# A change to a kernel

A Trainium2 kernel in raw Bass. Each change is traced through the code before it is run; then its result is given, and at the end why.

## The inputs

From the reference program:

~~~python
kernel_name = 'mk_adaln_attn_ffn_d2_seqx_r8_2a09cc'
~~~

The reference program's inputs, by name, type and shape:

~~~text
x: float32 [32, 32, 256]
itok_B_1_198: int32 [32]
itok_B_0_7: int32 [32]
cond_1: float32 [32, 1]
itok_Bx257_0_4111: int32 [32, 257]
itok_B_37_3939: int32 [32]
L0_cond_weights: float32 [200, 32, 32]
L0_attn_ln_g: float32 [256]
L0_attn_ln_b: float32 [256]
L0_attn_Wq: float32 [256, 256]
L0_attn_bq: float32 [256]
L0_attn_Wk: float32 [256, 256]
L0_attn_bk: float32 [256]
L0_attn_Wv: float32 [256, 256]
L0_attn_bv: float32 [256]
L0_attn_Wo: float32 [256, 256]
L0_attn_bo: float32 [256]
L0_cond2_Wg: float32 [256, 1024]
L0_cond2_Wu: float32 [256, 1024]
L0_cond2_Wd: float32 [1024, 256]
L0_cond2_Ag: float32 [8, 256, 16]
L0_cond2_Bg: float32 [8, 16, 1024]
L0_cond2_Au: float32 [8, 256, 16]
L0_cond2_Bu: float32 [8, 16, 1024]
L0_cond2_Ad: float32 [8, 1024, 16]
L0_cond2_Bd: float32 [8, 16, 256]
L0_ffn_w_gate: float32 [1024, 256]
L0_ffn_w_up: float32 [1024, 256]
L0_ffn_w_down: float32 [256, 1024]
L1_cond_Wq: float32 [256, 256]
L1_cond_Wk: float32 [256, 256]
L1_cond_Wv: float32 [256, 256]
L1_cond_Wo: float32 [256, 256]
L1_attn_Wq: float32 [256, 256]
L1_attn_Wk: float32 [256, 256]
L1_attn_Wv: float32 [256, 256]
L1_attn_Wo: float32 [256, 256]
L1_attn_bank_weights: float32 [16, 4]
L1_attn_memories: float32 [4, 16, 16, 16]
L1_attn_memory_norms: float32 [4, 16, 16]
L1_cond2_Wq: float32 [256, 256]
L1_cond2_Wk: float32 [128, 256]
L1_cond2_Wv: float32 [128, 256]
L1_cond2_Wo: float32 [256, 256]
L1_cond2_q_norm_scale: float32 [32]
L1_cond2_k_norm_scale: float32 [32]
L1_cond2_k_blocks: float32 [4112, 4, 16, 32]
L1_cond2_v_blocks: float32 [4112, 4, 16, 32]
L1_ffn_Wr: float32 [16, 256]
L1_ffn_bias: float32 [16]
L1_ffn_Wg: float32 [16, 256, 128]
L1_ffn_Wu: float32 [16, 256, 128]
L1_ffn_Wd: float32 [16, 128, 256]
L1_ffn_sWg: float32 [256, 128]
L1_ffn_sWu: float32 [256, 128]
L1_ffn_sWd: float32 [128, 256]
~~~

## The kernel

This version passes the check below. Parts that the changes do not touch are left out, as marked.

~~~python
import itertools
from contextlib import ExitStack
import numpy as np
import concourse.bass as bass
from concourse import mybir
F32 = mybir.dt.float32
F32R = mybir.dt.float32r
I32 = mybir.dt.int32
U32 = mybir.dt.uint32
ALU = mybir.AluOpType
ACT = mybir.ActivationFunctionType
AXX = mybir.AxisListType.X
# ... lines 13 to 16 left out
NT = T // P
HALF = T // 2
NH, HD = 16, 16
HID = 1024
NAD, RANK = 8, 16
NBANK = 4
# ... lines 23 to 30 left out
NOVER = 15
N_TILE = 16 + NOVER
# ... lines 33 to 36 left out
EARLY = ("ident", "ln_g", "ln_b", "adapter", "temp", "parity", "bq", "bk", "bo", "bk_parity")
# ... lines 38 to 41 left out
def constants():
    p = np.arange(P)
    c = {}
    c["ident"] = np.eye(P, dtype=np.float32)
# ... lines 46 to 82 left out
def layout(i):
# ... lines 84 to 88 left out
    small = dict(constants())
    small["ln_g"], small["ln_b"] = chunks(i["L0_attn_ln_g"][:, None]), chunks(i["L0_attn_ln_b"][:, None])
    for n in ("bq", "bk", "bo"):
        small[n] = chunks(i["L0_attn_" + n][:, None])
    split = np.zeros((P, KC, 2), np.float32)
    for a in range(2):
        pick = np.arange(P) // HD % 2 == a
        split[pick, :, a] = small["bk"][pick]
    small["bk_parity"] = split.reshape(P, KC * 2)
    small["bv"] = rows(i["L0_attn_bv"])
    small["temp"] = np.repeat(i["cond_1"].reshape(B // 4, 4), 32, axis=1).T
    small["qscale"], small["kscale"] = rows(i["L1_cond2_q_norm_scale"]), rows(i["L1_cond2_k_norm_scale"])
    small["rbias"] = rows(i["L1_ffn_bias"])
    bw = i["L1_attn_bank_weights"]
    small["bw_all"] = np.tile(np.repeat(bw, NBANK, axis=0), (2, 1))
    small["bw_own"] = np.tile(bw.reshape(-1, 1), (2, 1))
    nrm = i["L1_attn_memory_norms"]
    small["norm_all"] = np.tile(nrm.reshape(NBANK, -1), (2 * NH, 1))
    at, cols = {}, []
    n = 0
    for k in itertools.chain(EARLY, [k for k in small if k not in EARLY]):
        v = small[k]
# ... lines 111 to 113 left out
    f["small"] = np.concatenate(cols, axis=1)
# ... lines 115 to 160 left out
def program(nc, small_at, x_tok_d, x_feat_d, mix_table, small_d, ints_d, wA_d, wB_d, wF_d, wG_d, wL_d, wP_d,
            cache, wR_d, wE_d, out):
    new_kv = nc.dram_tensor("new_kv", [T, 2 * P], F32).ap()
    sorted_d = nc.dram_tensor("sorted", [N_TILE * P, ROW], F32).ap()
    chosen_d = nc.dram_tensor("chosen", [2 * T, D], F32).ap()
    MOE_COLS = (NE + 1) * MOE_W
    with ExitStack() as ctx:
        sems = {}
        def sem(name):
            if name not in sems:
                sems[name] = ctx.enter_context(nc.semaphore(name))
            return sems[name]
        def sb(name, cols, dt=F32):
            return ctx.enter_context(nc.sbuf_tensor(name, [P, cols], dt))
        small = sb("small", small_d.shape[1])
# ... lines 176 to 181 left out
        wpage = wbig[:, MOE_COLS:MOE_COLS + wP_d.shape[1]]
# ... lines 183 to 187 left out
        ps = ctx.enter_context(nc.psum_tensor("ps", [P, 8, 512], F32))
        def const(name):
            a, b = small_at[name]
            return small[:, a:b]
        def cut(t, at, n):
            return t[:, at:at + n]
        ident = const("ident")
# ... lines 195 to 263 left out
        class Attention:
# ... lines 265 to 275 left out
            def tensor(self, pe):
                s, inp = self.s, self.inp
                def project(w, q, bank, done):
                    for c in range(KC):
                        for k in range(KC):
                            mm = nc.tensor.matmul(ps[:, bank, c * D:(c + 1) * D], w[:, k, c * P:(c + 1) * P],
# ... lines 282 to 918 left out
        N_PREP = sum(1 for _ in prep_steps(None))
        N_SPREAD = 8 + NU + 9 + 9 + 4
        UNITS = 2 * HID // P
        def prep_schedule(first, later):
            counts, room, n = [], first, 0
            for k, (size, _) in enumerate(prep_steps(None)):
# ... lines 925 to 934 left out
        def prep_run(dve):
            steps = prep_steps(dve)
            done = [0]
            def run(n):
                for _ in range(n):
                    _, step = next(steps)
# ... lines 941 to 1140 left out
            exponent(1)
            for k in range(3):
                keep_repeat(1, k)
            keep_memories(0)
            for k in range(3, 8):
                keep_repeat(1, k)
            keep_memories(1)
        qmask = cut(work, 0, 8192).rearrange("p (b g h t) -> p b g h t", b=B, g=GRP, h=2)
        newkv = cut(work, 8192, 2048).rearrange("p (g f) -> p g f", g=NT)
        kTs = [cut(work, a, 640).rearrange("p (b j) -> p b j", b=4) for a in (10240, 8192)]
        kv = cut(wbig, 0, NGT * 256).rearrange("p (i f) -> p i f", i=NGT)
        raw_k = cut(wmid, 5120, 1024).rearrange("p (g k f) -> p g k f", g=NT, k=GRP)
        sqr_k = cut(wmid, 1024, 1024).rearrange("p (g k f) -> p g k f", g=NT, k=GRP)
        qtok = cut(wmid, 3072, 2048).rearrange("p (g f) -> p g f", g=NT)
        raw_q = cut(work, 0, 2048).rearrange("p (g k f) -> p g k f", g=NT, k=8)
        sqr_q = cut(work, 2048, 2048).rearrange("p (g k f) -> p g k f", g=NT, k=8)
        turns_q = cut(work, 4096, 2048).rearrange("p (m g k f) -> p m g k f", m=4, g=4, k=8)
        turns_k = cut(work, 6144, 1024).rearrange("p (m g k f) -> p m g k f", m=4, g=4, k=GRP)
        tables = cut(wmid, 0, 1024).rearrange("p (u m g f) -> p u m g f", u=2, m=4, g=NT)
        pT = cut(wmid, 0, 1024).rearrange("p (b a q) -> p b a q", b=4, a=2)
        plast = cut(wmid, 1024, 256).rearrange("p (a b j) -> p a b j", a=2, b=4)
        plastT = cut(wmid, 1280, 512).rearrange("p (r a q) -> p r a q", r=2, a=2)
        vlast = cut(wmid, 1792, 1024).rearrange("p (r b f) -> p r b f", r=2, b=4)
        pex = cut(wmid, 5120, 960).rearrange("p (r a j) -> p r a j", r=3, a=2)
        page_free = MOE_COLS + wP_d.shape[1]
        masks = split_buf("masks", wbig_at, page_free, B // 4 * NKEY).rearrange("p (q j) -> p q j", q=B // 4)
        token_r = split_buf("token_rows", wbig_at, page_free + B // 4 * NKEY, P)
        assert page_free + B // 4 * NKEY + P <= wbig.shape[1]
        pst = small_buf(B * 6).rearrange("p (b x) -> p b x", b=B)
        oT = cut(wmid, 3072, 2048).rearrange("p (h t) -> p h t", h=2)
        cT = cut(work, 0, 2048).rearrange("p (c t) -> p c t", c=KC)
        page_w = cut(wpage, 0, 1024).rearrange("p (c o) -> p c o", c=KC)
        page_wo = cut(wpage, 1024, KC * (D + NE)).rearrange("p (c o) -> p c o", c=KC)
        wo_turned = cut(wmid, 2048, 512).rearrange("p (c k) -> p c k", c=KC)
        LOGIT_BANK = 6
        gsc = small_buf(KC * PHD).rearrange("p (a f) -> p a f", a=2)
        KIND = dict(q=(0, 8, raw_q, sqr_q, turns_q), k=(1, GRP, raw_k, sqr_k, turns_k))
        KV_AT, Q_AT = 0, 4
        def half_of(name, n):
            u, heads, raw, sqr, turns = KIND[name]
            g = slice(4 * n, 4 * n + 4)
            ms = rms[:, 0:64] if name == "q" else rms[:, 64:96]
            ms = ms.rearrange("p (g k) -> p g k", g=NT)[:, g, :]
            if name == "q":
                o = qtok[:, g, :].rearrange("p g (k f) -> p g k f", k=8)
            else:
                o = newkv[:, g, 0:P].rearrange("p g (k f) -> p g k f", k=GRP)
            return heads, raw[:, g], sqr[:, g], turns, ms, o, tables[:, u, :, g, :]
        def make_tables(dve):
            nc.vector.tensor_scalar(gsc[:, 0, :], const("qscale"), 1.0, None, ALU.add).then_inc(sem("page_table"), 1)
            nc.vector.tensor_scalar(gsc[:, 1, :], const("kscale"), 1.0, None, ALU.add).then_inc(sem("page_table"), 1)
            dve.wait_ge(sem("page_table"), 2)
            dve.wait_ge(sem("rope_ready"), 2)
            for u in (1, 0):
                for m, (w, at) in enumerate(((cosb, 0), (sinb, 16), (cosb, 16), (sinb, 0))):
                    nc.vector.tensor_tensor(tables[:, u, m], w, gsc[:, u:u + 1, at:at + 16].to_broadcast([P, NT, 16]),
                                            ALU.mult).then_inc(sem("page_table"), 1)
        def make_masks(dve):
            for q in range(B // 4):
                nc.vector.scalar_tensor_tensor(masks[:, q, :], const("jstep"), thr[:, q:q + 1], const("band"),
                                               ALU.subtract, ALU.min).then_inc(sem("page_table"), 1)
        def rotate(dve, name, n):
            heads, raw, sqr, turns, ms, o, tab = half_of(name, n)
            tt, i = nc.vector.tensor_tensor, n + (0 if name == "k" else 2)
            at = 7 * i
            dve.wait_ge(sem("page_raw"), i + 1)
            dve.wait_ge(sem("page_table"), 10 if name == "q" else 6)
            if n:
                dve.wait_ge(sem("page_rope"), at - 1)
            for m, f in enumerate((0, 16, 16, 0)):
                tt(turns[:, m], raw[:, :, :, f:f + 16], tab[:, m].unsqueeze(2).to_broadcast([P, 4, heads, 16]), ALU.mult)\
                    .then_inc(sem("page_rope"), 1)
            dve.wait_ge(sem("page_sqr"), i + 1)
            nc.vector.tensor_reduce(ms, sqr, AXX, ALU.add).then_inc(sem("page_ms"), 1)
            dve.wait_ge(sem("page_ms"), 2 * i + 1)
            nc.vector.tensor_scalar(ms, ms, 1.0 / PHD, 1e-6, ALU.mult, ALU.add).then_inc(sem("page_ms"), 1)
            dve.wait_ge(sem("page_rope"), at + 4)
            tt(o[:, :, :, 0:16], turns[:, 0], turns[:, 1], ALU.subtract).then_inc(sem("page_rope"), 1)
            tt(o[:, :, :, 16:32], turns[:, 2], turns[:, 3], ALU.add).then_inc(sem("page_rope"), 1)
            dve.wait_ge(sem("page_sqrt"), i + 1)
# ... lines 1221 to 1226 stand in the diff
                for g in range(NT):
                    if at == KV_AT and g % 4 == 0:
                        pe.wait_ge(sem("lin_out"), 2 + g // 2)
                    for k in range(KC):
                        mm = nc.tensor.matmul(ps[:, at + g // 2, (g % 2) * D:(g % 2 + 1) * D], xT[:, k, g * P:(g + 1) * P],
# ... lines 1232 to 1242 stand in the diff
                    mm = nc.tensor.matmul(ps[:, 5, k * NE:(k + 1) * NE], wo_turned[:, c, k * P:(k + 1) * P],
                                          wrt[:, c * NE:(c + 1) * NE], start=(c == 0), stop=(c == KC - 1))
            mm.then_inc(sem("fold_done"), 1)
            for n in range(2):
                pe.wait_ge(sem("page_rot"), n + 3)
                pe.wait_ge(sem("page_v_raw"), 2)
                for hh in range(2):
                    for g in range(4 * n, 4 * n + 4):
# ... lines 1251 to 1256 stand in the diff
            def keys(q4):
                pe.wait_ge(sem(f"overlay{q4 % 4}"), 16 * 5 * (q4 // 4 + 1))
                if q4:
                    pe.wait_ge(sem("page_kT"), 2 * q4)
                for j in range(4):
                    nc.tensor.transpose(ps[:, 0, j * P:(j + 1) * P], kv[:, 4 * q4 + j, 0:P], ident)
                nc.tensor.transpose(ps[:, 1, 0:P], kv[:, B + q4, 0:P], ident).then_inc(sem("page_k"), 1)
            def scores(b):
                pe.wait_ge(sem("page_kT"), 2 * (b // 4) + 2)
                if b >= 2:
                    pe.wait_ge(sem("page_exp"), 2 * b - 2)
                j = slice(32 * (b % 4), 32 * (b % 4) + 32)
                nc.tensor.matmul(ps[:, 2 + b % 2, 0:2 * NKEY].rearrange("p (a j) -> p a j", a=2), token_r[j, :],
                                 masks[j, b // 4, :].unsqueeze(1).to_broadcast([32, 2, NKEY]), start=True, stop=False)
                for a in range(2):
                    mm = nc.tensor.matmul(ps[:, 2 + b % 2, a * NKEY:(a + 1) * NKEY],
                                          qmask[:, b, 2 * a:2 * a + 2, :, :].rearrange("p g h t -> p (g h t)"),
                                          kTs[b // 4 % 2][:, b % 4, :], start=False, stop=(a == 1))
                mm.then_inc(sem("page_scores"), 1)
            def turn(b):
                pe.wait_ge(sem("page_norm"), 2 * (b + 1))
                if b >= 2:
                    pe.wait_ge(sem("page_pT"), b - 1)
                for a in range(2):
                    tr = nc.tensor.transpose(ps[:, 4 + b % 2, a * P:(a + 1) * P], pex[:, b % 3, a, 0:P], ident)
                tr.then_inc(sem("page_turned"), 1)
            def turn_last(q4):
                if q4:
                    pe.wait_ge(sem("page_lT"), q4)
                for a in range(2):
                    tr = nc.tensor.transpose(ps[:, 6, a * P:(a + 1) * P],
                                             plast[:, a, :, :].rearrange("p b j -> p (b j)"), ident)
                tr.then_inc(sem("page_lturned"), 1)
            def values(q4):
                pe.wait_ge(sem("page_lT"), q4 + 1)
                pe.wait_ge(sem("page_pT"), 4 * q4 + 4)
                pe.wait_ge(sem("page_vlast"), q4 + 1)
                if q4:
                    pe.wait_ge(sem("page_o"), q4)
                for j in range(4):
                    for last in (True, False):
                        for g in range(GRP):
                            o = ps[32 * g:32 * g + 32, 7, 64 * j:64 * j + 64]
                            q = slice((g % 2) * 64, (g % 2) * 64 + 64)
                            v = slice(32 * g, 32 * g + 32)
                            if last:
                                nc.tensor.matmul(o, vlast[:, q4 % 2, j, v], plastT[:, q4 % 2, g // 2, q],
                                                 start=True, stop=False)
                            else:
                                mm = nc.tensor.matmul(o, kv[:, 4 * q4 + j, P:2 * P][:, v], pT[:, j, g // 2, q],
                                                      start=False, stop=True)
                mm.then_inc(sem("page_pv"), 1)
            def logits(q4):
                pe.wait_ge(sem("page_o"), q4 + 1)
                for k in range(KC):
                    mm = nc.tensor.matmul(ps[:, LOGIT_BANK, D + q4 * NE:D + (q4 + 1) * NE], oT[:, k, q4 * P:(q4 + 1) * P],
                                          page_wo[:, k, D:D + NE], start=(k == 0), stop=(k == KC - 1))
                mm.then_inc(sem("route_logit"), 1)
            pe.wait_ge(sem("fold_kept"), 2)
            keys(0)
            scores(0)
# ... lines 1318 to 1323 stand in the diff
                    keys(b // 4 + 1)
                if b >= 4 and b % 4 == 0:
                    turn_last(b // 4 - 1)
                if b >= 4 and b % 4 == 1:
                    values(b // 4 - 1)
                if b >= 4 and b % 4 == 3:
                    logits(b // 4 - 1)
            logits(B // 4 - 1)
        def page_vector(dve):
            tt = nc.vector.tensor_tensor
            for name in ("k", "q"):
                for n in range(2):
                    rotate(dve, name, n)
            for n in range(2):
                dve.wait_ge(sem("page_qt"), 2 * n + 1)
                for g in range(GRP):
                    nc.vector.tensor_scalar(qmask[:, 16 * n:16 * n + 16, g, 0, :],
                                            ps[:, n, :].rearrange("p (b t) -> p b t", t=S),
                                            const("quad16")[:, g:g + 1], None, ALU.mult).then_inc(sem("page_qm"), 1)
            def before(b):
                dve.wait_ge(sem("page_scores"), b + 1)
                nc.vector.tensor_reduce(pst[:, b, 0:2], ps[:, 2 + b % 2, 0:2 * NKEY].rearrange("p (a j) -> p a j", a=2),
                                        AXX, ALU.max, negate=True).then_inc(sem("page_max"), 1)
            def after(b):
                dve.wait_ge(sem("page_exp"), 2 * b + 2)
                nc.vector.reciprocal(pst[:, b, 4:6], pst[:, b, 2:4]).then_inc(sem("page_rec"), 1)
                dve.wait_ge(sem("page_rec"), b + 1)
                r = pst[:, b, 4:6].unsqueeze(2)
                if b % 4 == 0 and b:
                    dve.wait_ge(sem("page_lturned"), b // 4)
                x = pex[:, b % 3]
                tt(plast[:, :, b % 4, :], x[:, :, P:NKEY], r.to_broadcast([P, 2, S]), ALU.mult).then_inc(sem("page_norm"), 1)
                tt(x[:, :, 0:P], x[:, :, 0:P], r.to_broadcast([P, 2, P]), ALU.mult).then_inc(sem("page_norm"), 1)
            def keep(b):
                dve.wait_ge(sem("page_turned"), b + 1)
                if b % 4 == 0 and b:
                    dve.wait_ge(sem("page_pv"), b // 4)
                nc.vector.tensor_copy(pT[:, b % 4], ps[:, 4 + b % 2, 0:2 * P].rearrange("p (a q) -> p a q", a=2))\
                    .then_inc(sem("page_pT"), 1)
            for b in range(B + 2):
                if b < B:
                    before(b)
                if 1 <= b <= B:
                    after(b - 1)
                if b >= 2:
                    keep(b - 2)
        def page_scalar(act):
            def copies(name, n, bank, off):
                heads, raw, sqr, _, _, _, _ = half_of(name, n)
                got = ps[:, bank + 2 * n:bank + 2 * n + 2, :].rearrange("p b (g x) -> p (b g) x", g=2)
                i = n + (0 if name == "k" else 2)
                nc.scalar.activation(raw.rearrange("p g k f -> p g (k f)"), got[:, :, 0:heads * PHD],
                                     ACT.Copy).then_inc(sem("page_raw"), 1)
                act.wait_ge(sem("page_raw"), i + 1)
                nc.scalar.activation(sqr.rearrange("p g k f -> p (g k f)"), raw.rearrange("p g k f -> p (g k f)"),
                                     ACT.Square).then_inc(sem("page_sqr"), 1)
                if name == "k":
                    nc.scalar.activation(newkv[:, 4 * n:4 * n + 4, P:2 * P], got[:, :, P:2 * P],
                                         ACT.Copy).then_inc(sem("page_v_raw"), 1)
            def root(name, n):
                ms = half_of(name, n)[4]
                act.wait_ge(sem("page_ms"), 2 * (n + (0 if name == "k" else 2)) + 2)
                nc.scalar.activation(ms, ms, ACT.Sqrt).then_inc(sem("page_sqrt"), 1)
            act.wait_ge(sem("sorted_blank"), 16)
            for n in range(2):
                act.wait_ge(sem("page_proj"), n + 1)
                copies("k", n, KV_AT, 0)
                root("k", n)
            for n in range(2):
                act.wait_ge(sem("page_proj"), n + 3)
                copies("q", n, Q_AT, 0)
            root("q", 0)
            act.wait_ge(sem("fold_turned"), 1)
            nc.scalar.activation(wo_turned.rearrange("p c k -> p (c k)"), ps[:, 4, :], ACT.Copy).then_inc(sem("fold_kept"), 1)
            act.wait_ge(sem("fold_done"), 1)
            nc.scalar.activation(page_wo[:, :, D:D + NE], ps[:, 5, 0:KC * NE].rearrange("p (k e) -> p k e", k=KC), ACT.Copy)\
                .then_inc(sem("fold_kept"), 1)
            root("q", 1)
            act.wait_ge(sem("page_rot"), 4)
            for n in range(2):
# ... lines 1404 to 1458 left out
        def after(n, t=work, top=[r0 + 704]):
            top[0] += n
            return cut(t, top[0] - n, n)
        both, place, own = [after(P).rearrange("p (g e) -> p g e", g=NT) for _ in range(3)]
        before = after(P)
        placef = after(2 * NT).rearrange("p (c g) -> p c g", c=2)
        ebase, dbase, n128, tiles, ahead, delta = [after(NE) for _ in range(6)]
# ... lines 1466 to 1468 left out
        x_tile = cut(wbig, 0, N_TILE * ROW).rearrange("p (t f) -> p t f", t=N_TILE)
# ... lines 1470 to 1479 left out
        runs = [after((4 + NT) * NE).rearrange("p (g e) -> p g e", e=NE) for _ in range(2)]
# ... lines 1481 to 1562 left out
            assert step[0] == ROUTE_PICKED
            link(tt(runs[0][:, 4:4 + NT, :], wgt, oh, ALU.add))
            link(tt(runs[1][:, 4:4 + NT, :], runs[0][:, 4:4 + NT, :], runs[0][:, 3:3 + NT, :], ALU.add))
            link(tt(runs[0][:, 4:4 + NT, :], runs[1][:, 4:4 + NT, :], runs[1][:, 2:2 + NT, :], ALU.add))
            step_done(tt(runs[1][:, 4:4 + NT, :], runs[0][:, 4:4 + NT, :], runs[0][:, 0:NT, :], ALU.add))
            assert step[0] == ROUTE_UPTO
            dve.wait_ge(sem("route_exp"), 2)
            link(nc.vector.tensor_reduce(rst[:, :, 2], prb, AXX, ALU.add))
            link(nc.vector.scalar_tensor_tensor(rst[:, :, 3], rst[:, :, 2], 1e-9, rst[:, :, 0], ALU.mult, ALU.add))
            link(tt(rst[:, :, 3], rst[:, :, 3], rst[:, :, 1], ALU.add))
            link(nc.vector.reciprocal(rst[:, :, 4], rst[:, :, 3]))
            for c in range(2):
                step_done(tt(rows_of[c][:, :, D], rst[:, :, c], rst[:, :, 4], ALU.mult))
            dve.wait_ge(sem("route_rank"), 1)
            rank = ps[:, 2, P:2 * P].rearrange("p (g e) -> p g e", g=NT)
            over_experts = lambda a: a.unsqueeze(1).to_broadcast([P, NT, NE])
            step_done(ts(own, rank, float(P), None, ALU.is_ge))
            step_done(tt(place, rank, over_experts(ebase), ALU.add))
            link(ts(n128, ps[:, 2, 2 * P:2 * P + NE], 1.0 / P, None, ALU.mult))
            link(tt(steps7, n128.unsqueeze(2).to_broadcast([P, NE, 7]), e16[:, 1:8].unsqueeze(1).to_broadcast([P, NE, 7]),
                    ALU.is_gt))
            link(nc.vector.tensor_reduce(tiles, steps7, AXX, ALU.add))
            link(tt(pairs_lt, pairs_lt, tiles.unsqueeze(1).to_broadcast([P, NE, NE]), ALU.mult))
            link(nc.vector.tensor_reduce(ahead, pairs_lt, AXX, ALU.add))
            link(nc.vector.scalar_tensor_tensor(delta, ahead, float(P), dbase, ALU.mult, ALU.add))
            link(tt(own, own, over_experts(delta), ALU.mult))
            link(tt(place, place, own, ALU.add))
            for c, pick in enumerate((oh, wgt)):
                link(tt(own, place, pick, ALU.mult))
                link(nc.vector.tensor_reduce(placef[:, c], own, AXX, ALU.add))
                nc.vector.tensor_copy(placei[:, c], placef[:, c]).then_inc(sem("route_place"), 1)
            state["route_step"] = step[0]
            for n in range(2):
                for c in range(KC):
                    dve.wait_ge(sem("page_wo"), 2 * n + c + 1)
                    nc.vector.tensor_copy(cT[:, c, n * HALF:(n + 1) * HALF], ps[:, WO_BANK[n][c], :]).then_inc(sem("page_out"), 1)
        def over_vector(dve):
            tt, ts = nc.vector.tensor_tensor, nc.vector.tensor_scalar
            step = [state["route_step"]]
            def link(ins):
                ins.then_inc(sem("route_step"), 1)
                step[0] += 1
                dve.wait_ge(sem("route_step"), step[0])
            by_tile = lambda a: a.unsqueeze(1).to_broadcast([P, NOVER, NE])
            number = const("e16")[:, 0:NOVER].unsqueeze(2).to_broadcast([P, NOVER, NE])
            link(tt(upto, ahead, tiles, ALU.add))
            link(tt(over_oh, by_tile(ahead), number, ALU.is_le))
            link(tt(over_b, by_tile(upto), number, ALU.is_le))
            link(tt(over_oh, over_oh, over_b, ALU.subtract))
            link(tt(over_t, over_oh, by_tile(const("e16")), ALU.mult))
            link(nc.vector.tensor_reduce(jw, over_t, AXX, ALU.add))
            link(ts(jw, jw, float(P), const("slot_at"), ALU.mult, ALU.add))
            nc.vector.tensor_copy(over_w, jw).then_inc(sem("route_place"), 1)
        def tile_x(t):
            return x_tile[:, t, :]
        def tile_w(t):
            return w_low[:, t, :] if t < LOW else w_high[:, t - LOW, :] if t < NE else w_over[t - NE]
        def experts_tensor(pe):
            def turn(t):
                pe.wait_ge(sem(f"x_read{0 if t < 4 else 1 if t < NE else 2}"), 16)
                if t >= 2:
                    pe.wait_ge(sem("tile_x"), t - 1)
                for k in range(KC):
                    tr = nc.tensor.transpose(ps[:, 6 + t % 2, k * P:(k + 1) * P], tile_x(t)[:, k * P:(k + 1) * P], ident)
                tr.then_inc(sem("tile_turned"), 1)
            def gate_up(t):
                pe.wait_ge(sem("tile_x"), t + 1)
                if t >= NE:
                    pe.wait_ge(sem(f"w_over{(t - NE) % 3}"), 16 * ((t - NE) // 3 + 1))
                if t >= 2:
                    pe.wait_ge(sem("tile_h"), t - 1)
                for m in range(2):
                    for k in range(KC):
                        mm = nc.tensor.matmul(ps[:, t % 2, m * P:(m + 1) * P], tile_w(t)[:, (2 * m + k) * P:(2 * m + k + 1) * P],
                                              x_turned[:, t % 2, k * P:(k + 1) * P], start=(k == 0), stop=(k == KC - 1))
                mm.then_inc(sem("tile_gu"), 1)
            def down(t):
                pe.wait_ge(sem("tile_h"), t + 1)
                if t >= 2:
                    pe.wait_ge(sem("tile_y"), t - 1)
                nc.tensor.matmul(ps[:, 4 + t % 2, 0:D], unit_h[:, t % 2, :], tile_w(t)[:, 2 * D:3 * D], start=True, stop=True)\
                    .then_inc(sem("tile_down"), 1)
# ... lines 1645 to 1650 stand in the diff
                if 1 <= t <= N_TILE:
# ... lines 1652 to 1657 stand in the diff
                for k in range(KC):
                    for c in range(2):
                        mm = nc.tensor.matmul(ps[:, 2 * (g // 2) + k, (g % 2) * P:(g % 2 + 1) * P],
                                              chosen[:, g, c, k * P:(k + 1) * P], ident, start=(c == 0), stop=(c == 1))
                if g % 2 == 1:
                    mm.then_inc(sem("chosen_sum"), 1)
        def experts_vector(dve):
            def keep_x(t):
                dve.wait_ge(sem("tile_turned"), t + 1)
                if t >= 2:
                    dve.wait_ge(sem("tile_gu"), t - 1)
                nc.vector.tensor_copy(x_turned[:, t % 2, :], ps[:, 6 + t % 2, 0:D]).then_inc(sem("tile_x"), 1)
            def hidden(t):
                dve.wait_ge(sem("tile_act"), t + 1)
                if t >= 2:
                    dve.wait_ge(sem("tile_down"), t - 1)
                nc.vector.tensor_tensor(unit_h[:, t % 2, :], ps[:, t % 2, P:2 * P], unit[:, t % 2, :], ALU.mult)\
                    .then_inc(sem("tile_h"), 1)
            for t in range(N_TILE + 1):
                if t < N_TILE:
                    keep_x(t)
                if t >= 1:
                    hidden(t - 1)
            for q in range(4):
                dve.wait_ge(sem("chosen_sum"), q + 1)
                for k in range(KC):
                    to = xT[:, k, q * D:(q + 1) * D]
                    nc.vector.tensor_tensor(to, ps[:, 2 * q + k, 0:D], to, ALU.add)\
                        .then_inc(sem("ffn_out"), 1)
        def experts_scalar(act):
            for t in range(N_TILE + 1):
                if t < N_TILE:
                    act.wait_ge(sem("tile_gu"), t + 1)
                    if t >= 2:
                        act.wait_ge(sem("tile_h"), t - 1)
                    nc.scalar.activation(unit[:, t % 2, :], ps[:, t % 2, 0:P], ACT.Silu).then_inc(sem("tile_act"), 1)
                if t >= 1:
                    u = t - 1
                    act.wait_ge(sem("tile_down"), u + 1)
                    if u == 0:
                        act.wait_ge(sem("sent"), 16 * 2 * NT)
                    if u >= 8 and u % 4 == 0:
                        act.wait_ge(sem(f"y_sent{u // 4 % 2}"), 64 * (u // 8))
                    nc.scalar.activation(y_tile[:, u % 8, :], ps[:, 4 + u % 2, 0:D], ACT.Copy, scale=tile_x(u)[:, D:D + 1])\
                        .then_inc(sem("tile_y"), 1)
        def experts_gpsimd(pool):
            send = nc.gpsimd.indirect_dma_start
            by = lambda rows: bass.IndirectOffsetOnAxis(ap=rows.bitcast(U32), axis=0)
            pool.wait_ge(sem("sorted_blank"), 16)
            for c in range(2):
                pool.wait_ge(sem("route_place"), c + 1)
                for g in range(NT):
                    if g % 2 == 0:
                        pool.wait_ge(sem("rows_kept"), g + c + 1)
                    send(sorted_d, by(placei[:, c, g:g + 1]), rows_of[c][:, g, :], None).then_inc(sem("sent"), 16)
            for t in range(N_TILE):
                pool.wait_ge(sem("tile_y"), t + 1)
                send(chosen_d, by(tile_x(t)[:, D + 1:ROW]), y_tile[:, t % 8, :], None, bounds_check=2 * T - 1, oob_is_err=False)\
                    .then_inc(sem(f"y_sent{t // 4 % 2}"), 16)
        def route_scalar(act):
            act.wait_ge(sem("route_step"), ROUTE_SHIFTED)
            nc.scalar.activation(prb, prb, ACT.Exp).then_inc(sem("route_exp"), 1)
            nc.scalar.activation(rst[:, :, 0:2], rst[:, :, 0:2], ACT.Exp).then_inc(sem("route_exp"), 1)
            for b in range(4):
                act.wait_ge(sem("rows_made"), b + 1)
                for c in range(2):
                    nc.scalar.activation(rows_of[c][:, 2 * b:2 * b + 2, 0:D],
                                         ps[:, ROW_BANK[b], :].rearrange("p (g f) -> p g f", g=2), ACT.Copy)\
                        .then_inc(sem("rows_kept"), 1)
        att_a = Attention(xnT, 0, ("mix_out", 0), ("ld_wA", 16), True, xT)
        att_b = Attention(xT, 2048, ("ffn_out", 4), ("ld_late", 48), False, yT)
        att_b.beside_tensor = lambda pe, c: lin_query(pe, 0, c)
        att_b.beside_vector = lin_first_vector
        att_b.beside_scalar = lin_first_scalar
        def weights(base, *shapes):
            got = []
            for k, n in shapes:
                got.append(cut(wbig, base, k * n).rearrange("p (k n) -> p k n", k=k))
                base += k * n
            return got
# ... lines 1738 to 1749 left out
        def prep_tensor(pe, i):
# ... lines 1751 to 1753 left out
            nc.tensor.transpose(ps[:, 3, 0:B], krow[:, 0:P], ident[0:B, 0:B])
# ... lines 1755 to 1783 left out
        def _(sp):
            sp.dma_start(ints[:, :], ints_d).then_inc(sem("ld_ints"), 16)
            sp.dma_start(x_tok.rearrange("p g f -> p (g f)"), x_tok_d).then_inc(sem("ld_x_tok"), 16)
            sp.dma_start(small[:, 0:n_early], small_d[:, 0:n_early]).then_inc(sem("ld_early"), 16)
# ... lines 1788 to 1791 left out
            sp.dma_start(small[:, n_early:], small_d[:, n_early:]).then_inc(sem("ld_small"), 16)
# ... lines 1793 to 1805 left out
            sp.dma_start(sorted_d.rearrange("(t p) f -> p t f", p=P),
                         blank.unsqueeze(1).to_broadcast([P, N_TILE, ROW])).then_inc(sem("sorted_blank"), 16)
            sp.wait_ge(sem("ffn_out"), 8)
            sp.dma_start(wpage, wP_d).then_inc(sem("ld_wP"), 16)
# ... lines 1810 to 1814 left out
            for n in range(2):
                sp.wait_ge(sem("page_rot"), n + 1)
                sp.wait_ge(sem("page_v_raw"), n + 1)
                sp.dma_start(new_kv[n * HALF:(n + 1) * HALF, :].rearrange("(g p) f -> p g f", p=P),
                             newkv[:, 4 * n:4 * n + 4, :]).then_inc(sem("page_new"), 16)
            sp.wait_ge(sem("sent"), 16 * 2 * NT)
            sp.wait_ge(sem("ffn_up_done"), moe.count("up_done", 2))
            for n, t in enumerate((slice(0, 4), slice(4, NE), slice(NE, N_TILE))):
# ... lines 1823 to 1843 left out
        def _(pool):
# ... lines 1845 to 1881 left out
        def _(act):
# ... lines 1883 to 1902 left out
        def _(dve):
# ... lines 1904 to 1958 left out
        def _(pe):
# ... lines 1960 to 1967 left out
            def mix_turn(h):
                for c in range(KC):
                    for g in range(4 * h, 4 * h + 4):
                        pe.wait_ge(sem("mix_norm"), g + 1)
                        tr = nc.tensor.transpose(ps[:, 4 + 2 * c + h, (g % 4) * P:(g % 4 + 1) * P],
                                                 xn_tok[:, g, c * P:(c + 1) * P], ident)
# ... lines 1974 to 1990 left out
def kernel(**inputs):
# ... lines 1992 to 1996 left out
    for name in ("x_tok", "x_feat", "mix_table", "small", "ints", "wA", "wB", "wF", "wG", "wL", "wP", "cache", "wR", "wE"):
# ... lines 1998 to 2004 left out
~~~

## The check

Each version is built for the chip and then run in the instruction-level simulator with its race detector on. The run must end, and the outputs must be finite and agree with the reference within bounds. A version can fail by a data race, a semaphore race, a deadlock, NaN or inf, wrong values, a read of memory that it has not written, or a refusal by the build. The simulator fills memory that was never written with NaN and refuses most reads of bytes that still belong to an earlier tile. The race detector takes semaphore waits and drains, with what follows from them, as order. Queue order serves between TensorE's matmuls and transposes, except in the row-tile case below; on another engine it does not order a compute instruction's write after an earlier compute instruction's read, whatever the distance. It also counts as data races, when nothing orders them, two engines on one PSUM bank and 32-partition quadrant, reads included; two matmuls from different row tiles of one tiling mode into one bank and quadrant; and two Pool instructions in which different Q7 cores both read or both write the same 16 partitions, the cores being counted from each operand's start partition. A wait on an engine's compute instruction covers its earlier compute instructions. Most reads of SBUF or PSUM bytes last written under another tensor's name are refused, padding included.

## Change 1, to the kernel above

~~~diff
--- before.py
+++ after.py
@@ -1221,6 +1221,9 @@
             nc.vector.reciprocal(ms, ms).then_inc(sem("page_rope"), 1)
             dve.wait_ge(sem("page_rope"), at + 7)
             tt(o, o, ms.unsqueeze(3).to_broadcast([P, 4, heads, PHD]), ALU.mult).then_inc(sem("page_rot"), 1)
+        def unread(n, bank):
+            for _ in range(n):
+                nc.tensor.matmul(ps[:, bank, :], ident, wpage[:, 0:512], start=True, stop=True)
         def page_tensor(pe):
             pe.wait_ge(sem("ld_wP"), 16)
             for at, cols in ((KV_AT, slice(2 * P, 4 * P)), (Q_AT, slice(0, 2 * P))):
@@ -1232,11 +1235,14 @@
                                               page_w[:, k, cols], start=(k == 0), stop=(k == KC - 1))
                     if g % 4 == 3:
                         mm.then_inc(sem("page_proj"), 1)
+            pe.wait_ge(sem("page_v_raw"), 2)
+            unread(2, 3)
             pe.wait_ge(sem("page_raw"), 4)
             for c in range(KC):
                 for k in range(KC):
                     tr = nc.tensor.transpose(ps[:, 4, c * D + k * P:c * D + (k + 1) * P], page_wo[:, k, c * P:(c + 1) * P], ident)
             tr.then_inc(sem("fold_turned"), 1)
+            unread(2, 3)
             pe.wait_ge(sem("fold_kept"), 1)
             for k in range(KC):
                 for c in range(KC):
@@ -1251,6 +1257,9 @@
                         tr = nc.tensor.transpose(ps[:, 2 * hh + n, (g % 4) * P:(g % 4 + 1) * P],
                                                  qtok[:, g, hh * P:(hh + 1) * P], ident)
                     tr.then_inc(sem("page_qt"), 1)
+                if n == 0:
+                    unread(9, 3)
+            unread(8, 7)
             pe.wait_ge(sem("page_qm"), 16)
             pe.wait_ge(sem("page_table"), 10 + B // 4)
             pe.wait_ge(sem("page_token"), 1)
@@ -1318,6 +1327,8 @@
             for b in range(B + 2):
                 if b + 1 < B:
                     scores(b + 1)
+                if b == 0:
+                    unread(2, 7)
                 if 1 <= b <= B:
                     turn(b - 1)
                 if b % 4 == 1 and b // 4 + 1 < B // 4:
@@ -1645,6 +1656,10 @@
             pe.wait_ge(sem("ffn_h_ready"), moe.count("h_ready", 2))
             pe.wait_ge(sem("ffn_out"), moe.count("out", 4))
             pe.wait_ge(sem("ld_wE_low"), 16)
+            for n in range(9, 2 * NT + 1):
+                pe.wait_ge(sem("sent"), 16 * n)
+                unread(2, 0)
+            unread(7, 0)
             for t in range(N_TILE + 2):
                 if t < N_TILE:
                     turn(t)
@@ -1652,6 +1667,8 @@
                     gate_up(t - 1)
                 if t >= 2:
                     down(t - 2)
+            pe.wait_ge(sem("tile_h"), N_TILE)
+            unread(15, 0)
             for g in range(NT):
                 if g % 2 == 0:
                     pe.wait_ge(sem(f"chosen{g // 2}"), 32)
~~~

### Trace

1. The diff, hunk by hunk.
 - Hunk 1 adds `unread(n, bank)`: n full matmuls, stationary `ident`, moving `wpage[:, 0:512]`, output `ps[:, bank, :]`, no increment.
 - Hunk 2 adds a PE wait on `page_v_raw` >= 2, `unread(2, 3)`, and another `unread(2, 3)` after the `fold_turned` transposes.
 - Hunk 3 adds `unread(9, 3)` when n == 0 in the qtok loop, and `unread(8, 7)` after that loop.
 - Hunk 4 adds `unread(2, 7)` at b == 0.
 - Hunk 5 adds, before the expert loop, PE waits on `sent` at 16*9 up to 16*16, each followed by `unread(2, 0)`, then `unread(7, 0)`.
 - Hunk 6 adds a wait on `tile_h` >= N_TILE and `unread(15, 0)`.

2. Is the new matmul legal? `ident` is [128, 128] fp32 and the moving operand is 512 fp32 columns, so the output is 512 fp32, exactly one 2 KiB bank. The Trainium skill (PSUM) allows one bank per matmul. `start=True` overwrites and clears only that bank's bits. The moving bytes are the first half of `page_w`, loaded by `sp.dma_start(wpage, wP_d)`, and `pe.wait_ge(sem("ld_wP"), 16)` opens `page_tensor`. Legal, and written before the first read.

3. Bank 3 at hunk 2. K/V projections use `at + g // 2` = 0..3, so bank 3 holds g = 6, 7. ScalarE reads it in `copies("k", 1, ...)`: first into `raw`, then into `newkv`, which increments `page_v_raw` to 2. `sqr` reads `raw`, not PSUM. The new wait therefore covers both reads. Can that wait hang? ScalarE reaches the increment after `page_proj` >= 2. Before `copies("k", 1)` comes `root("k", 0)`, which needs `page_ms` 2 from VectorE, and that needs only `page_raw`, `page_sqr` and table values. All PE projections are already issued by then. No cycle.

4. Second `unread(2, 3)` and `unread(9, 3)`. The fold uses banks 4 and 5. The qtok transposes write bank `2 * hh + n`: for n = 0 banks 0 and 2, for n = 1 banks 1 and 3. Does `unread(9, 3)` destroy query data? It stands after n = 0 and before n = 1, and bank 3 is filled only at n = 1. PE matmuls complete in order, so the transposes land last. Closed.

5. Bank 7 in hunks 3 and 4. Q projections fill banks 4..7. `pe.wait_ge(sem("page_raw"), 4)` covers the ScalarE copy from banks 6 and 7. The next printed use of bank 7 is `values(0)` at b = 5, after both additions, and its matmuls open with `start=True`. The printed attention code between them uses 0..3 for queries, keys and scores, and 4, 5 for turns. `unread(2, 7)` sits between `scores(1)`, on bank 3, and `turn`, with no half-open group in bank 7. The 32-row matmuls of `scores` write banks 2 and 3, not 7, so they form no row-tile pair in bank 7. Closed on the printed lines.

6. Does anything rewrite `wpage[:, 0:512]` during attention? `page_wo` starts at column 1024, and masks and token rows start at `page_free`, above the page. The cache area `kv` starts at wbig column 0; `keys` reaches index B + 7 = 39, so it needs 10240 columns. MOE_W is left out, so the distance to MOE_COLS cannot be formed exactly. No collision is shown.

7. Hunk 6. Gate/up writes bank `t % 2`; the last tile, 30, uses bank 0. ScalarE reads columns 0:P before `tile_act`. VectorE reads P:2P, and `hidden(30)` makes `tile_h` 31 after waiting for `tile_act` 31. The wait at N_TILE = 31 therefore covers both readers. `down(30)` already waited for the same value, so it adds no hang. The `chosen` sums rewrite bank 0 later on the same engine with `start=(c == 0)`. Closed for PSUM.

8. Hunk 5, bank 0. The old first write there was `gate_up(0)`, after `tile_x` >= 1. The new write comes earlier, after `ffn_h_ready`, `ffn_out` and `sent`. The FFN's bank map is left out, so whether those two FFN waits cover every bank 0 reader cannot be settled. Likewise `w_over` placement is left out, so an overlap of its loads with `wpage` stays open. Neither is counted as a fault.

9. Hunk 5, the semaphore. Who increments `sent`? Only `send(sorted_d, ...).then_inc(sem("sent"), 16)`, for c in 0..1 and g in 0..7: sixteen indirect DMAs, total 256. The printed waits on it before the change are ScalarE's `16 * 2 * NT` and SP's `16 * 2 * NT`, both 256, the full total. At that value every increment must have arrived, so no ambiguity exists.

10. The new waits are 144, 160, ..., 240, 256. Is each DMA held back until PE or anyone has seen the previous one? Pool's trips: c = 0, g = 0 waits `route_place` 1 and `rows_kept` 1, then sends; g = 1 sends at once; g = 2 waits `rows_kept` 3. For c = 1 the first trip waits `route_place` 2 and `rows_kept` 2, g = 6 waits `rows_kept` 8. None of these waits is on `sent`, and nothing Pool waits for depends on PE's new waits. The ninth send (c = 1, g = 0) and the tenth (g = 1) are issued back to back, so both can be in flight, with earlier ones as well.

11. Could queue order on Pool serve here? The Trainium skill (DMA) says a DMA's 16 increments come from up to 16 engines that finish independently, and that with two DMAs in flight on one semaphore a wait for 16·(k+1) can pass before DMA k has fully landed. So `sent` >= 144 can be met by, for example, 15 increments of the ninth DMA and one of the tenth. That is a wait which different increments can meet. The same holds at 160 through 240; only 256 is unambiguous.

12. Is it harmless because `unread` reads nothing of `sorted_d`? The values are unaffected, and the SP wait at 256 still guards the data. The check, however, judges the wait itself. The surrounding code avoids this form: `y_sent0` and `y_sent1` alternate in groups of four; the wait at u = 8 for 64 precedes tile 8's `tile_y`, which gates the next increment on that semaphore; `w_over` is split over three semaphores and `x_read` over three. `sent` has no such gate.

13. Can hunk 5 deadlock? The sends depend on routing, the row copies and `sorted_blank`. The SP `x_read` loads need 256 anyway before `turn(0)`, so PE already depended on all sends. No new cycle.

14. Weighing. The attention additions close; their riskiest is `unread(2, 3)` on bank 3, closed by `page_v_raw` >= 2. The expert-phase bank 0 and weight overlap remain unproved. The fault that stands on the printed lines is the set of intermediate waits on `sent` over ungated DMAs, present whatever the timing. The forecast is a semaphore race at the first of them, 16 * 9.

Verdict before the run: it fails with a semaphore race (chance of passing: 17 in 100).

### Result

The version failed with a semaphore race.

~~~text
SemaphoreRace: PE (I-6664) waits for semaphore $125 sent >= 144, which can be met by Pool (I-876) (incremented it to 16), Pool (I-879) (incremented it to 32), Pool (I-883) (incremented it to 48), Pool (I-886) (incremented it to 64), Pool (I-890) (incremented it to 80), Pool (I-893) (incremented it to 96), Pool (I-897) (incremented it to 112), Pool (I-900) (incremented it to 128), Pool (I-905) (incremented it to 144) and also by Pool (I-900) (incremented it to 128), Pool (I-905) (incremented it to 144), Pool (I-908) (incremented it to 160), Pool (I-912) (incremented it to 176), Pool (I-915) (incremented it to 192), Pool (I-919) (incremented it to 208), Pool (I-922) (incremented it to 224), Pool (I-926) (incremented it to 240), Pool (I-929) (incremented it to 256): on hardware the wait may pass after either.
~~~

## Trying a fix

Step 11 found this fault: PE's wait for `sent` >= 144 admits increments through I-905 or through I-929, as step 10's ungated sends allow. A repair can use complete totals on separate semaphores without new names; `overlay0` to `overlay3`, finished at 160, can each carry one pair released by `rows_kept`.

~~~diff
--- before.py
+++ after.py
@@ -1657,7 +1657,8 @@
             pe.wait_ge(sem("ffn_out"), moe.count("out", 4))
             pe.wait_ge(sem("ld_wE_low"), 16)
-            for n in range(9, 2 * NT + 1):
-                pe.wait_ge(sem("sent"), 16 * n)
-                unread(2, 0)
+            pe.wait_ge(sem("sent"), 16 * NT)
+            for n in range(NT // 2):
+                pe.wait_ge(sem(f"overlay{n}"), 16 * (5 * 2 + 2))
+                unread(4, 0)
             unread(7, 0)
             for t in range(N_TILE + 2):
@@ -1713,5 +1714,7 @@
                     act.wait_ge(sem("tile_down"), u + 1)
                     if u == 0:
-                        act.wait_ge(sem("sent"), 16 * 2 * NT)
+                        act.wait_ge(sem("sent"), 16 * NT)
+                        for n in range(NT // 2):
+                            act.wait_ge(sem(f"overlay{n}"), 16 * (5 * 2 + 2))
                     if u >= 8 and u % 4 == 0:
                         act.wait_ge(sem(f"y_sent{u // 4 % 2}"), 64 * (u // 8))
@@ -1727,5 +1730,6 @@
                     if g % 2 == 0:
                         pool.wait_ge(sem("rows_kept"), g + c + 1)
-                    send(sorted_d, by(placei[:, c, g:g + 1]), rows_of[c][:, g, :], None).then_inc(sem("sent"), 16)
+                    send(sorted_d, by(placei[:, c, g:g + 1]), rows_of[c][:, g, :], None)\
+                        .then_inc(sem("sent") if c == 0 else sem(f"overlay{g // 2}"), 16)
             for t in range(N_TILE):
                 pool.wait_ge(sem("tile_y"), t + 1)
@@ -1835,5 +1839,7 @@
                 sp.dma_start(new_kv[n * HALF:(n + 1) * HALF, :].rearrange("(g p) f -> p g f", p=P),
                              newkv[:, 4 * n:4 * n + 4, :]).then_inc(sem("page_new"), 16)
-            sp.wait_ge(sem("sent"), 16 * 2 * NT)
+            sp.wait_ge(sem("sent"), 16 * NT)
+            for n in range(NT // 2):
+                sp.wait_ge(sem(f"overlay{n}"), 16 * (5 * 2 + 2))
             sp.wait_ge(sem("ffn_up_done"), moe.count("up_done", 2))
             for n, t in enumerate((slice(0, 4), slice(4, NE), slice(NE, N_TILE))):
~~~

`keys(4)` to `keys(7)` wait for 160 on the four overlay semaphores before the logits that lead to `route_place`, so the reused increments follow all earlier ones. Two sends bring each to 192, and eight bring `sent` to 128; every wait takes a full total. A left-out increment on an overlay or wait for `sent` at 256 would break this. Bank 0 readers and loads over `wpage` in left-out code are the larger risk. Chance of passing: 66 in 100.

The patched version failed with a data race.

~~~text
RaceCondition: Single-core race (core 0)
WRITE(wbig) without proper synchronization with prior op READ(wbig) which is PE instruction #2404, but this WRITE is only synchronized with PE instructions through #2381. The current op is SDMA packets on HWDGE queue of SP (qSPDynamicHW) engines 0,1,2,3,4,5,6,7,8,9,10,11,12,13,14,15 (#29 on engine 0).
Prior Instruction I-6698 :  PE Matmult out=[dt.float32@ps_set:[[4096, 128], [1, 512]]] in=[dt.float32@wbig_set+13056:[[16128, 128], [1, 512]], dt.float32@small_set:[[2868, 128], [1, 128]]] start_tensor_calc=True stop_tensor_calc=True tile_size=(128, 128) tile_position=(0, 0) 
[cut]
~~~

### A second try, on top of the first

The first try's cause held and its fault is gone; another fault that it hid now shows. The message names PE I-6698, instruction #2404, reading 512 columns of `wbig` from 13056 with output at bank 0: a matmul of `unread` over `wpage[:, 0:512]`. An SP DMA, likely an overflow weight load, rewrites those bytes and is ordered only after PE #2381. The expert phase adds 4 x 4 + 7 = 23 such matmuls before its loop, and 2381 + 23 = 2404, so the load likely waits for PE work from before all of them. The moving operand in `unread`, set by change 1, keeps the page in use too long. A repair can use a moving operand that nothing rewrites. `ident`, read until the `chosen` sums, repeated four times supplies 512 columns; delaying the load would need left-out lines.

~~~diff
--- before.py
+++ after.py
@@ -1224,5 +1224,6 @@
         def unread(n, bank):
             for _ in range(n):
-                nc.tensor.matmul(ps[:, bank, :], ident, wpage[:, 0:512], start=True, stop=True)
+                nc.tensor.matmul(ps[:, bank, :].rearrange("p (k j) -> p k j", k=4), ident,
+                                 ident.unsqueeze(1).to_broadcast([P, 4, P]), start=True, stop=True)
         def page_tensor(pe):
             pe.wait_ge(sem("ld_wP"), 16)
~~~

No `unread` touches `wbig` any more, in attention or among the experts, so no load there can race with one. The repeated operand has the form that `scores` uses with `masks`, four times 128 columns fill the same bank, and `ident` is loaded long before. Counts and matmul numbers stay. What remains is a fault after the stopping point: the later waits on the overlay semaphores, or a left-out bank 0 reader. Both seem unlikely. Chance of passing: 88 in 100.

The patched version passed the check.

The run confirms both cures in the simulator, with bank 0 and the attention additions kept; the patched version was not run on a chip. It gives up four of the eight pacing points: each wait now covers two sends, with four matmuls behind it. "every wait takes a full total" holds of the waits that the patch writes, not of every wait on the reused semaphores: `keys(0)` waits for 80 of the 192 of `overlay0`. That partial count is safe against the two added sends because they come after that wait. That they stood at 160 and which load wrote the page rest on left-out lines.

## Why change 1 failed

The Trainium skill (DMA) gives the deciding rule: a DMA's engines finish independently, so DMAs in flight on one semaphore can fill each other's count. Nothing in Pool's loop gates a send on an earlier one's landing. Before the change SP and ScalarE waited only for 256, which needs every increment; the waits from 160 to 240 were as open as the first.

The second fault follows another rule: a DMA that overwrites bytes must be ordered after their last read. A wait for earlier PE work does not cover a read that PE issues later. Before the change the printed PE code took its last operand from the lower part of the page in the projections, long before the experts.

On a chip the early pass is real, but `unread` reads only `ident` and `wpage`, not `sorted_d`, and the loop's last trip waits for 256 before `turn(0)`. This race by itself therefore harms no data; only the checker objects.

The trace in hindsight. The forecast was right, and for the true cause of the first message. Step 11 decided it, on the send list of step 10; steps 9 to 12 recount correctly. One detail is false: step 5 leaves out bank 6, which `turn_last(0)` writes at b = 4, before `values(0)` at b = 5; bank 7 is still untouched between, so its conclusion holds. Steps 6 and 8 left two points open. The second run puts the page at column 13056 of `wbig`, above the 10240 columns of `kv`, and shows that the overlap which step 8 did not count as a fault was one: a DMA issued from SP rewrites the page. The patched version passed with `unread` still in bank 0, so the bank question of step 8 closes in the simulator. It also keeps the additions in banks 3 and 7 and the `tile_h` wait, which supports the conclusions of steps 3 to 5 and 7, with only the moving operand changed.

To carry over. When a change adds a wait on a semaphore shared by several DMAs, check that every increment which the count leaves out is ordered after that wait or after the increments that it counts; a partial count over DMAs ordered in neither way is ambiguous even if nothing is read behind it. When it adds a late read of a buffer, check also that what overwrites the buffer is ordered after that read, directly or through other waits.
